# A change to a kernel

A Trainium2 kernel in raw Bass. Each change is traced through the code before it is run; then its result is given, and at the end why.

## The inputs

From the reference program:

~~~python
kernel_name = 'mk_prb_d2_jaxref_r8_4bf721'
~~~

The reference program's inputs, by name, type and shape:

~~~text
L0_attn_x: float32 [2, 1024, 512]
L0_attn_Wqkv: float32 [512, 384]
L0_attn_bqkv: float32 [384]
L0_attn_Wo: float32 [128, 512]
L0_attn_bo: float32 [512]
L0_ffn_W_res: float32 [16, 512]
L0_ffn_W_pre: float32 [4, 512]
L0_ffn_W_post: float32 [4, 512]
L0_ffn_H_res_base: float32 [4, 4]
L0_ffn_H_pre_base: float32 [4]
L0_ffn_H_post_base: float32 [4]
L0_ffn_gate: float32 [1]
L0_ffn_W_branch: float32 [128, 128]
L1_attn_Wq: float32 [4096, 512]
L1_attn_Wk_down: float32 [256, 512]
L1_attn_Wv_down: float32 [256, 512]
L1_attn_Wk_up: float32 [1024, 256]
L1_attn_Wv_up: float32 [1024, 256]
L1_attn_Wo: float32 [512, 4096]
L1_ffn_weight: float32 [512, 512]
L1_ffn_lora_A: float32 [8, 512, 16]
L1_ffn_lora_B: float32 [8, 16, 512]
L1_ffn_gw1: float32 [32, 512]
L1_ffn_gb1: float32 [32]
L1_ffn_ln_gamma: float32 [32]
L1_ffn_ln_beta: float32 [32]
L1_ffn_gw2: float32 [8, 32]
L1_ffn_gb2: float32 [8]
~~~

## The kernel

This version passes the check below. Parts that the changes do not touch are left out, as marked.

~~~python
from contextlib import ExitStack
import numpy as np
import concourse.bass as bass
from concourse import mybir
F32 = mybir.dt.float32
F32R = mybir.dt.float32r
BF16 = mybir.dt.bfloat16
ALU = mybir.AluOpType
ACT = mybir.ActivationFunctionType
AX = mybir.AxisListType
P = 128
B, S, HID = 2, 1024, 512
N = B * S
NT = N // P
TB = S // P
CH = HID // P
D = 128
LN_EPS = 1e-5
RMS_EPS = 1.1920929e-07
NS = 4
NZ = NS * NS
NLOG = NZ + 2 * NS
TAU = 0.1
# ... lines 24 to 29 stand in the diff
LATW = KV_HEADS * LAT
LC = LATW // P
KVW = KV_HEADS * D
EXP, TOPK, RANK = 8, 2, 16
GH = 4 * EXP
ALPHA = 1.0 / RANK
CAPACITY = int(3.0 * N / EXP)
SMALL0, SMALL1 = 3 + NLOG + HID, 2 * GH + EXP * GH + EXP + 1
SCALE = float(D) ** -0.5
MASKED = -1e30
class Shared:
# ... lines 41 to 45 left out
    def end_stage(self):
        while self.cleared:
            self.nc.release_semaphore(self.cleared.pop())
        self.nc.clear_and_free_semaphores(self.own)
# ... lines 50 to 56 stand in the diff
    def __init__(self, nc, kb, end):
        self.nc, self.at, self.end = nc, kb, end
    def __call__(self, name, shape, dt=F32):
        kb = self.at
        bytes_ = (2 if dt == BF16 else 4) * int(np.prod(shape[1:]))
        self.at += -(-bytes_ // 32) * 32 / 1024
        assert self.at <= self.end, (name, self.at, self.end)
        return placed(self.nc, name, kb, shape, dt)
def mm3(pe, out, terms, start=True, stop=True):
    n = len(terms)
    for i, (wh, wl, xh, xl) in enumerate(terms):
        pe.matmul(out, wh, xh, start=start and i == 0, stop=False)
        pe.matmul(out, wh, xl, start=False, stop=False)
        last = pe.matmul(out, wl, xh, start=False, stop=stop and i == n - 1)
    return last
def f32(ap):
    return ap.bitcast(F32)
def split_weights(pool, m, w_hi, w, k, n, ok):
# ... lines 75 to 80 stand in the diff
            return m.semaphore(name)
        xT0_h, xT0_l = placed(nc, "xT0_h", XT, [P, CH, N], F32R), placed(nc, "xT0_l", WQ, [P, CH, N], F32R)
        wqkv = m.xn0[:, NT - 3:NT, :].rearrange("p t c -> p (t c)").rearrange("p (c f) -> p c f", c=CH)
        weights = Column(nc, 162, 178)
        wqkv2_h, wqkv2_l = weights("wqkv2_h", [P, CH, 3 * D], F32R), weights("wqkv2_l", [P, CH, 3 * D], F32R)
# ... lines 86 to 115 stand in the diff
            for n in range(4):
                sp.dma_start(x1[:, TQ * n:TQ * n + TQ, :],
                             a["x"][512 * n:512 * n + 512, :]
                             .rearrange("(t p) c -> p t c", p=P)).then_inc(x_in[n], 16)
            sp.wait_ge(w_in, 16 * W_LOADS)
# ... lines 121 to 127 left out
        def _(pool):
            pool.memset(m.ident[:], 0.0).then_inc(const, 1)
            pool.memset(m.ones[:], 1.0).then_inc(const, 1)
            pool.memset(m.zero[:], 0.0).then_inc(const, 1)
            pool.memset(mhalf[:], -0.5).then_inc(const, 1)
# ... lines 133 to 205 stand in the diff
            act.dma_start(wqkv, a["w_qkv"]).then_inc(w_in, 16)
            act.dma_start(small[:], a["small0"]).then_inc(w_in, 16)
# ... lines 208 to 303 stand in the diff
        y = placed(nc, "y", 154, [P, NT, D])
        PT_SLOTS = 3
# ... lines 306 to 312 stand in the diff
        scaled, summed, factor_ok = ([sem(f"b_{n}{i}") for i in range(PARTS)] for n in ("scaled", "summed", "factor"))
        k_ok, factors, logs_ok, z_ok, mix_ok = sem("b_k"), sem("b_factors"), sem("b_logs"), sem("b_z"), sem("b_mix")
        xp_ok, xp_mm, xpT_ok, y_mm, y_ok = (sem("b_" + n) for n in ("xp", "xpmm", "xpT", "ymm", "y"))
        s_mm, smax, p_exp, p_inv = (sem("b_" + n) for n in ("smm", "smax", "pexp", "pinv"))
# ... lines 317 to 341 stand in the diff
            sp.dma_start(m.xn_s, xn[:, TB:NT, :]).then_inc(later, 16)
            sp.wait_ge(y_ok, 4)
            sp.dma_start(m.y_s, y[:, TB:NT, :]).then_inc(later, 16)
            sp.wait_ge(later, 32)
# ... lines 346 to 352 stand in the diff
                        for k in range(PARTS):
                            factor = wide_rows(part_of(row, k)) if half else wide_cols(part_of(col, k))
                            pool.wait_ge(factor_ok[k], it * 2 + (have + half))
                            pool.tensor_tensor(part_of(T, k), part_of(K, k), factor, ALU.mult).then_inc(scaled[k], 1)
        @block.vector
        def _(dve):
            done = 0
            def after(ins):
                nonlocal done
# ... lines 362 to 373 stand in the diff
                after(dve.tensor_reduce(rwm[:], pq, AX.X, ALU.max))
                after(dve.tensor_tensor(rw[:], pq, wide(rwm), ALU.subtract))
                assert done == RW_MAX
            def weights(_):
# ... lines 378 to 382 left out
            def gates(_):
                dve.wait_ge(gate_ok, 1)
                after(dve.tensor_scalar(gate[:, 1:2], gate[:, 1:2], 1.0, None, ALU.add))
                after(dve.reciprocal(gate[:, 2:3], gate[:, 1:2]))
# ... lines 387 to 399 stand in the diff
            def add_heads(t):
                dve.wait_ge(wo_mm, t + 1)
# ... lines 402 to 416 stand in the diff
                    dve.wait_ge(logs_ok, 2)
                    after(dve.tensor_tensor(Z[:], Z[:], wide_rows(lrow[:]), ALU.add))
                    dve.tensor_tensor(Z[:], Z[:], wide_cols(lcol[:]), ALU.add).then_inc(z_ok, 1)
                    for k in range(PARTS):
                        dve.memset(part_of(col, k), 1.0).then_inc(factor_ok[k], 1)
                for half in range(before, before + 2 * count):
                    for k in range(PARTS):
                        by = turned_part(part_of(T, k)) if half % 2 else part_of(T, k)
                        dve.wait_ge(scaled[k], half + 1)
                        dve.tensor_reduce(part_of(sm, k), by, AX.X, ALU.add).then_inc(summed[k], 1)
# ... lines 427 to 459 left out
            assert not between, (at, between)
            for n, t in enumerate(BY_ACT):
                dve.wait_ge(part_mm, (NS + 1) * (n + 1))
                dve.wait_ge(x1_ok, t + 1)
# ... lines 464 to 473 stand in the diff
            act.activation(rw[:], rw[:], ACT.Exp).then_inc(rw_exp, 1)
            def share(n):
                act.wait_ge(chain, RW_DONE)
                for k in range(UQ):
                    t = UQ * n + k
                    for j in range(NS):
                        act.activation(shares[:, k, j, :], xn[:, t, j * D:(j + 1) * D], ACT.Copy,
                                       scale=rw[:, t, 0, j:j + 1]).then_inc(xp_ok, 1)
# ... lines 482 to 493 left out
            for unit in range(UNITS + 1):
                for qt in range(UQ):
                    if unit:
                        if qt == 0:
                            take_y(unit - 1)
                        for j in TURNS[qt]:
                            n = TB * (unit - 1) + j
                            act.wait_ge(t_mm, n + 1)
                            if n >= PT_SLOTS:
                                act.wait_ge(pv_mm, n - PT_SLOTS + 1)
# ... lines 504 to 512 stand in the diff
                            act.activation(m.col1[:], m.lcol1[:], ACT.Exp)
                if unit:
                    act.wait_ge(pv_mm, TB * unit)
                    act.activation(oT[:], bank[6][:], ACT.Copy).then_inc(o_ok, 1)
                if unit < UNITS:
                    share(unit)
                if unit == 1:
                    logs()
                if unit < UNITS:
                    turn_xp(unit)
                if unit == 2:
                    act.wait_ge(m.ffn_in, 16 * 5)
                    for high, low in m.right[0][:-1]:
                        act.activation(high[:], f32(low[:]), ACT.Copy).then_inc(m.ffn_hi, 1)
# ... lines 527 to 539 left out
        def _(pe):
# ... lines 541 to 553 left out
            for unit in range(UNITS + 1):
                b, bp = unit * UQ // TB, (unit - 1) * UQ // TB
                for qt in range(UQ):
                    if unit < UNITS:
# ... lines 558 to 563 left out
                        last.then_inc(s_mm, 1)
                    if unit:
                        def turn(j):
# ... lines 567 to 569 left out
                            for k in range(UQ):
                                ins = pe.transpose(bank[n % 2][:, k * P:(k + 1) * P], probs[:, (unit - 1) % 2, k, j * P:(j + 1) * P], m.ident[:])
# ... lines 572 to 578 stand in the diff
                            pe.wait_ge(y_ok, unit)
                            turn(1)
                        for j in WEIGHS[qt]:
                            n = TB * (unit - 1) + j
                            pe.wait_ge(t_ok, n + 1)
                            if j == 0 and unit > 1:
                                pe.wait_ge(x1_ok, UQ * (unit - 1))
# ... lines 586 to 596 left out
                if unit < UNITS:
                    branch_in(unit)
            pe.wait_ge(p_exp, NT)
            for n, t in enumerate(BY_ACT):
# ... lines 601 to 607 stand in the diff
        def sem(name):
            return m.semaphore(f"c{b}_{name}")
        def at(name, kb, shape, dt=F32):
            return placed(nc, f"{name}{b}", kb, shape, dt)
        first, final = b == 0, b == B - 1
        TQ, HALVES = 4, 2
        x1 = m.acc[:, TB * b:TB * b + TB, :]
# ... lines 615 to 619 left out
        SLOTS = 4
        xn, st_kv = at("xn1", 162, [P, TB, HID]), at("kv_out", 162, [P, SLOTS, 2, 512], F32R)
# ... lines 622 to 624 left out
        col = Column(nc, 194, KEPT)
        sb = lambda name, shape, dt=F32: col(f"{name}{b}", shape, dt)
# ... lines 627 to 630 left out
        stat, mv = sb("st1", [P, TB, 6]), sb("mv1", [P, TB, 2])
        veps, rstd, mhalf = sb("veps1", [P, TB]), sb("rstd1", [P, TB]), sb("mhalf1", [P, TB])
        h, hs = sb("h", [P, TB, GH]), sb("hs", [P, TB, GH])
        hstat = sb("hstat", [P, 3, TB])
        gates, score, rev = sb("gates", [P, TB, EXP]), sb("score", [P, TB, EXP]), sb("rev", [P, TB, EXP])
        top, best, tg = sb("top", [P, TOPK, TB]), sb("best", [P, TB]), sb("tg", [P, TOPK, TB])
# ... lines 637 to 642 stand in the diff
        st_done, mv_done, var_eps, rstd_ok, xn_ok = sem("st"), sem("mv"), sem("var"), sem("rstd"), sem("xn")
        xT_mm, xT_hi, xT_lo = sem("xTmm"), sem("xThi"), sem("xTlo")
        h_mm, hT_ok, ht_mm, h_ok, lr_mm, lr_ok = (sem(n) for n in ("hmm", "hT", "htmm", "h", "lrmm", "lr"))
        main_mm, main_ok = sem("main"), sem("mainok")
        chain, hvar, hrstd, diff, ediff, cnt_mm = (sem(n) for n in ("chain", "hvar", "hrstd", "diff", "ediff", "cnt"))
# ... lines 648 to 660 left out
        @block.sync
# ... lines 662 to 667 stand in the diff
                for k, (high, low) in enumerate(RIGHT):
# ... lines 669 to 705 left out
        def _(pool):
# ... lines 707 to 712 left out
            for n in range(HALVES):
# ... lines 714 to 721 left out
                pool.tensor_tensor(rstd[:, cols], veps[:, cols], mhalf[:, cols], ALU.pow).then_inc(rstd_ok, 1)
            if first:
                for high, low in ((gw1_h, gw1_l), (la_h, la_l), (dn_h, dn_l), (lb_h, lb_l)):
                    split_low(high[:], low[:])
                for kv in range(2):
                    pool.wait_ge(p_in[kv], 16)
                    for c in range(LC):
                        for k in range(2):
                            ks = slice(512 * k, 512 * k + 512)
# ... lines 731 to 736 stand in the diff
            for c in range(CH):
                split_weights(pool, m, m.w_hi[b], m.wq[b], c, c + 1, m.wq_ok[b])
        def latent_parts(d, bk):
# ... lines 740 to 748 left out
            def stats(n):
                for t in range(TQ * n, TQ * n + TQ):
                    dve.bn_stats(stat[:, t, :], x1[:, t, :]).then_inc(st_done, 1)
                for t in range(TQ * n, TQ * n + TQ):
                    dve.wait_ge(st_done, t + 1)
                    dve.bn_aggr(mv[:, t, :], stat[:, t, :]).then_inc(mv_done, 1)
            def norm(t):
                dve.wait_ge(rstd_ok, t // TQ + 1)
                dve.wait_ge(mv_done, t // TQ * TQ + TQ)
                dve.tensor_scalar(xn[:, t, :], x1[:, t, :], mv[:, t, 0:1], rstd[:, t:t + 1], ALU.subtract,
                                  ALU.mult).then_inc(xn_ok, 1)
            def low_xT(t):
                dve.wait_ge(xT_hi, t + 1)
                cols = slice(t * P, t * P + P)
                dve.tensor_tensor(xT_l[:, :, cols], bank[t % 2][:].rearrange("p (c t) -> p c t", c=CH),
                                  f32(xT_h[:, :, cols]), ALU.subtract).then_inc(xT_lo, 1)
# ... lines 765 to 781 left out
            def after(ins):
                nonlocal steps
                steps += 1
                ins.then_inc(chain, 1)
                dve.wait_ge(chain, steps)
# ... lines 787 to 899 left out
            def high_xT(t):
                act.wait_ge(xT_mm, t + 1)
                act.activation(xT_h[:, :, t * P:t * P + P], bank[t % 2][:].rearrange("p (c t) -> p c t", c=CH),
                               ACT.Copy).then_inc(xT_hi, 1)
# ... lines 904 to 943 left out
            def turn_x(t):
                pe.wait_ge(xn_ok, t + 1)
                if t >= 2:
                    pe.wait_ge(xT_lo, t - 1)
                for c in range(CH):
                    last = pe.transpose(bank[t % 2][:, c * P:(c + 1) * P], xn[:, t, c * P:(c + 1) * P], m.ident[:])
                last.then_inc(xT_mm, 1)
# ... lines 951 to 1055 left out
def layer1_attention(nc, a, m, bank, bank2, out, b):
    with ExitStack() as ctx:
        def sem(name):
            return m.semaphore(f"{name}{b}")
# ... lines 1060 to 1062 left out
        def sb(name, shape, dt=F32):
            return named(f"{name}{b}", shape, dt)
# ... lines 1065 to 1069 left out
        probs = [sb("probs_even", [P, REP, S]), sb("probs_odd", [P, REP, S - P])]
# ... lines 1071 to 1075 left out
        nmax, rsum, rinv = (sb(n, [P, TB, REP]) for n in ("nmax", "rsum", "rinv"))
# ... lines 1077 to 1079 left out
        s_mm, s_max, p_exp, p_inv, p_ok, p_last = (sem("e_" + n) for n in ("s_mm", "s_max", "p_exp", "p_inv", "p_ok", "p_last"))
# ... lines 1081 to 1109 left out
        T_BANK, O_BANK, W_BANK = 4, 6, 7
        def w_bank(u):
            return bank[W_BANK if u < TB - 2 else T_BANK + u % 2]
        def q_bank(k, first=False):
# ... lines 1114 to 1324 left out
            def scaling(half):
                pool.wait_ge(factor_ok, factors(half))
                pool.tensor_tensor(T1, m.k1[:], over_rows(m.row1) if half % 2 else over_cols(m.col1), ALU.mult).then_inc(scaled, 1)
# ... lines 1328 to 1542 left out
def program(nc, a, out):
    with ExitStack() as ctx:
        psum = ctx.enter_context(nc.psum_tensor("psum", [P, 8 * 512], F32))
        bank = [psum[:, 512 * i:512 * i + 512] for i in range(8)]
        bank2 = [psum[:, 512 * i:512 * i + 1024] for i in range(7)]
        m = Shared(nc)
        m.acc = placed(nc, "acc", 0, [P, NT, HID])
        consts = Column(nc, 32, XT)
# ... lines 1551 to 1556 stand in the diff
        m.mix, m.rw = kept("mix", [P, NT, NS, NS]), kept("rw", [P, NT, 2, NS])
        m.k1, m.gate = kept("later_k", [P, TB, NS, NS]), kept("gate", [P, 4])
        m.lrow1, m.lcol1 = kept("later_lrow", [P, TB, NS]), kept("later_lcol", [P, TB, NS])
# ... lines 1560 to 1577 left out
        m.q0, m.k0, m.v0 = placed(nc, "q0", 130, [P, N]), placed(nc, "k0", 138, [P, N]), placed(nc, "v0", 146, [P, NT, D])
        m.logits = placed(nc, "logits", 194, [P, NT, NLOG])
# ... lines 1580 to 1648 left out
~~~

## The check

Each version is built for the chip and then run in the instruction-level simulator with its race detector on. The run must end, and the outputs must be finite and agree with the reference within bounds. A version can fail by a data race, a semaphore race, a deadlock, NaN or inf, wrong values, a read of memory that it has not written, or a refusal by the build. The simulator fills memory that was never written with NaN and refuses most reads of bytes that still belong to an earlier tile.

## Change 1, to the kernel above

~~~diff
--- before.py
+++ after.py
@@ -24,6 +24,7 @@
 SINKHORN_ITERS = 50
 SINKHORN_CHUNK = 25
 LATER_CHUNK = 20
+PARTS, EARLY_HALVES = 2, 32
 HEADS, KV_HEADS = 32, 8
 REP = HEADS // KV_HEADS
 LAT = D // 4
@@ -50,7 +51,7 @@
         self.cleared = [self.nc.alloc_semaphore(f"cleared{s.num}", s.num) for s in self.own]
         self.own = []
 BASE = 16512
-XT, WQ, WO, REST, KEPT = 34, 66, 82, 98, 204
+XT, WQ, WO, REST, SCALING, KEPT = 34, 66, 82, 98, 202, 204
 def placed(nc, name, kb, shape, dt=F32):
     return nc.alloc_sbuf_tensor_at(name, shape, dt, offset=BASE + int(kb * 1024))
 class Column:
@@ -75,6 +76,14 @@
     pool.tensor_tensor(w[:, 0, k, :], f32(w[:, 1, k, :]), m.zero[:].to_broadcast([P, w.shape[3]]), ALU.add).then_inc(w_hi, 1)
     pool.wait_ge(w_hi, n)
     pool.tensor_tensor(w[:, 1, k, :], f32(w[:, 1, k, :]), f32(w[:, 0, k, :]), ALU.subtract).then_inc(ok, 1)
+def turned_part(x):
+    return x.rearrange("p t i j -> p t j i")
+def part_of(x, k):
+    return x[:, k * (TB // PARTS):(k + 1) * (TB // PARTS)]
+def wide_rows(x):
+    return x.unsqueeze(3).to_broadcast([P, x.shape[1], NS, NS])
+def wide_cols(x):
+    return x.unsqueeze(2).to_broadcast([P, x.shape[1], NS, NS])
 def layer0_project(nc, a, m, bank):
     with ExitStack() as ctx:
         def sem(name):
@@ -86,30 +95,38 @@
         wlog, lgT = weights("wlog", [P, CH, P]), weights("lgT0", [NLOG, 512])
         logs = Column(nc, 190, 194)
         wlogT_h, wlogT_l = logs("wlogT_h", [P, CH, P], F32R), logs("wlogT_l", [P, CH, P], F32R)
-        sb = Column(nc, 196, 207.8)
+        sb = Column(nc, 196, SCALING)
         small = sb("small0", [P, SMALL0])
         bqkv, zbase, bo = small[:, 0:3], small[:, 3:3 + NLOG], small[:, 3 + NLOG:SMALL0]
         st = sb("st0", [P, NT, 6])
         mv = sb("mv0", [P, NT, 2])
         rstd = sb("rstd0", [P, NT])
-        ssq = sb("ssq0", [P, NT])
         rms = sb("rms0", [P, NT])
         tmpv = sb("tmpv0", [P, 2, NT])
         mhalf = sb("mhalf0", [P, NT])
-        junk = sb("junk0", [P, HID], BF16)
+        bq = sb("bq0", [P, 1])
         vT = sb("vT0", [P, 512])
         xn, x1 = m.xn0, m.acc
+        Z, K, T = m.sk_z, m.sk_k, m.mix
         x_in = [sem(f"a_x_in{n}") for n in range(4)]
-        w_in, const = sem("a_w_in"), sem("a_const")
+        w_in, const, bq_ok = sem("a_w_in"), sem("a_const"), sem("a_bq")
         st_done, mv_done, var_eps, rstd_ok, xn_ok = sem("a_st"), sem("a_mv"), sem("a_var"), sem("a_rstd"), sem("a_xn")
-        ssq_ok, rms_in, rms_ok = sem("a_ssq"), sem("a_rmsin"), sem("a_rms")
+        square, rms_ok, bo_ok = sem("a_square"), sem("a_rms"), sem("a_bo")
         wl_hi, wl_lo, wq_hi, wq_lo = sem("a_wlhi"), sem("a_wllo"), sem("a_wqhi"), sem("a_wqlo")
         xT_mm, xT_hi, xT_lo = sem("a_xTmm"), sem("a_xThi"), sem("a_xTlo")
-        job_mm, qk_ok = sem("a_jobmm"), sem("a_qk")
+        job_mm, lgj_mm, qk_ok = sem("a_jobmm"), sem("a_lgjmm"), sem("a_qk")
         vT_ok, lgT_ok = sem("a_vT"), sem("a_lgT")
         v_mm, v_ok, lg_mm, lg_ok = sem("a_vmm"), sem("a_v"), sem("a_lgmm"), sem("a_lg")
+        head_done, k_ok = sem("a_head"), sem("a_k")
+        scaled, summed, factor_ok = ([sem(f"a_{n}{i}") for i in range(PARTS)] for n in ("scaled", "summed", "factor"))
         TQ = 4
         W_LOADS = 3
+        HEAD = 5
+        RSTD_LATE = 6
+        def turn_bank(t):
+            return bank[(0, 1, 6, 7)[t % 4] if t < TB else t % 2]
+        def log_place(n):
+            return bank[4 if n < 2 else 7][:, (n % 2) * TQ * NLOG:(n % 2 + 1) * TQ * NLOG]
         block = ctx.enter_context(nc.Block())
         @block.sync
         def _(sp):
@@ -133,73 +150,126 @@
             pool.wait_ge(const, 4)
             pool.affine_select(out=m.ident[:], in_=m.ident[:], compare_op=ALU.not_equal, fill=1.0,
                                base=0, pattern=[[-1, P]], channel_multiplier=1).then_inc(const, 1)
+            def rstd_of(n):
+                cols = slice(TQ * n, TQ * n + TQ)
+                pool.wait_ge(mv_done, TQ * (n + 1))
+                pool.tensor_scalar(tmpv[:, 0, cols], mv[:, cols, 1], 1.0, LN_EPS, ALU.mult, ALU.add).then_inc(var_eps, 1)
+                pool.wait_ge(var_eps, n + 1)
+                pool.tensor_tensor(rstd[:, cols], tmpv[:, 0, cols], mhalf[:, cols], ALU.pow).then_inc(rstd_ok, 1)
+            def rms_of(half):
+                cols = slice(TB * half, TB * half + TB)
+                pool.wait_ge(rstd_ok, 2 * half + 2)
+                pool.tensor_tensor(tmpv[:, 1, cols], mv[:, cols, 1], rstd[:, cols], ALU.mult).then_inc(square, 1)
+                pool.wait_ge(square, 3 * half + 1)
+                pool.tensor_tensor(tmpv[:, 1, cols], tmpv[:, 1, cols], rstd[:, cols], ALU.mult).then_inc(square, 1)
+                pool.wait_ge(square, 3 * half + 2)
+                pool.tensor_scalar(tmpv[:, 1, cols], tmpv[:, 1, cols], 1.0, RMS_EPS, ALU.mult, ALU.add).then_inc(square, 1)
+                pool.wait_ge(square, 3 * half + 3)
+                pool.tensor_tensor(rms[:, cols], tmpv[:, 1, cols], mhalf[:, cols], ALU.pow).then_inc(rms_ok, 1)
+            def add_bo(t):
+                pool.tensor_tensor(x1[:, t, :], x1[:, t, :], bo, ALU.add).then_inc(bo_ok, 1)
+            rstd_of(0)
+            pool.wait_ge(w_in, 16 * W_LOADS)
+            pool.tensor_scalar(bq[:], bqkv[:, 0:1], SCALE, None, ALU.mult).then_inc(bq_ok, 1)
+            pool.wait_ge(xn_ok, TQ)
+            add_bo(0)
+            add_bo(1)
+            rstd_of(1)
+            pool.wait_ge(xn_ok, 2 * TQ)
             pool.wait_ge(wq_hi, 1)
             pool.tensor_tensor(wqkv2_l[:], wqkv, f32(wqkv2_h[:]), ALU.subtract).then_inc(wq_lo, 1)
-            def rms_of(n):
-                cols = slice(TQ * n, TQ * n + TQ)
-                pool.wait_ge(ssq_ok, TQ * (n + 1))
-                pool.tensor_scalar(tmpv[:, 1, cols], ssq[:, cols], 1.0 / HID, RMS_EPS, ALU.mult,
-                                   ALU.add).then_inc(rms_in, 1)
-                pool.wait_ge(rms_in, n + 1)
-                pool.tensor_tensor(rms[:, cols], tmpv[:, 1, cols], mhalf[:, cols], ALU.pow).then_inc(rms_ok, 1)
-            for n in range(4):
-                cols = slice(TQ * n, TQ * n + TQ)
-                pool.wait_ge(mv_done, TQ * (n + 1))
-                pool.tensor_scalar(tmpv[:, 0, cols], mv[:, cols, 1], 1.0, LN_EPS, ALU.mult,
-                                   ALU.add).then_inc(var_eps, 1)
-                pool.wait_ge(var_eps, n + 1)
-                pool.tensor_tensor(rstd[:, cols], tmpv[:, 0, cols], mhalf[:, cols], ALU.pow).then_inc(rstd_ok, 1)
-                if n:
-                    rms_of(n - 1)
-            rms_of(3)
-            pool.wait_ge(w_in, 16 * W_LOADS)
-            for t in range(NT):
-                pool.wait_ge(xn_ok, t + 1)
-                pool.tensor_tensor(x1[:, t, :], x1[:, t, :], bo, ALU.add)
+            rms_of(0)
+            add_bo(2)
+            rstd_of(2)
+            add_bo(3)
+            pool.wait_ge(k_ok, 1)
+            for half in range(EARLY_HALVES):
+                for k in range(PARTS):
+                    factor = wide_rows(part_of(m.sk_row, k)) if half % 2 else wide_cols(part_of(m.sk_col, k))
+                    pool.wait_ge(factor_ok[k], half + 1)
+                    pool.tensor_tensor(part_of(T, k), part_of(K, k), factor, ALU.mult).then_inc(scaled[k], 1)
+                if half == RSTD_LATE:
+                    rstd_of(3)
+                    rms_of(1)
         @block.vector
         def _(dve):
+            done = 0
+            def after(ins):
+                nonlocal done
+                done += 1
+                ins.then_inc(head_done, 1)
+                dve.wait_ge(head_done, done)
+            def stat(t):
+                dve.bn_stats(st[:, t, :], x1[:, t, :]).then_inc(st_done, 1)
+            def aggregate(n):
+                for t in range(TQ * n, TQ * n + TQ):
+                    dve.wait_ge(st_done, t + 1)
+                    dve.bn_aggr(mv[:, t, :], st[:, t, :]).then_inc(mv_done, 1)
             def stats(n):
                 dve.wait_ge(x_in[n], 16)
                 for t in range(TQ * n, TQ * n + TQ):
-                    dve.bn_stats(st[:, t, :], x1[:, t, :]).then_inc(st_done, 1)
-                for t in range(TQ * n, TQ * n + TQ):
-                    dve.wait_ge(st_done, t + 1)
-                    dve.bn_aggr(mv[:, t, :], st[:, t, :]).then_inc(mv_done, 1)
-            def norm(n):
-                dve.wait_ge(rstd_ok, n + 1)
-                if n == 3:
-                    dve.wait_ge(wq_lo, 1)
-                for t in range(TQ * n, TQ * n + TQ):
-                    if t == TQ * n:
-                        dve.wait_ge(mv_done, TQ * n + TQ)
-                    dve.tensor_scalar(xn[:, t, :], x1[:, t, :], mv[:, t, 0:1], rstd[:, t:t + 1], ALU.subtract,
-                                      ALU.mult).then_inc(xn_ok, 1)
-            def low_xT(n):
-                for t in range(TQ * n, TQ * n + TQ):
-                    dve.wait_ge(xT_hi, t + 1)
-                    cols = slice(t * P, t * P + P)
-                    dve.tensor_tensor(xT0_l[:, :, cols], bank[t % 2][:].rearrange("p (c t) -> p c t", c=CH),
-                                      f32(xT0_h[:, :, cols]), ALU.subtract).then_inc(xT_lo, 1)
+                    stat(t)
+                aggregate(n)
+            def norm(t):
+                if t % TQ == 0:
+                    dve.wait_ge(rstd_ok, t // TQ + 1)
+                    dve.wait_ge(mv_done, t + TQ)
+                    if t == 3 * TQ:
+                        dve.wait_ge(wq_lo, 1)
+                dve.tensor_scalar(xn[:, t, :], x1[:, t, :], mv[:, t, 0:1], rstd[:, t:t + 1], ALU.subtract,
+                                  ALU.mult).then_inc(xn_ok, 1)
+            def low_xT(t):
+                dve.wait_ge(xT_hi, t + 1)
+                cols = slice(t * P, t * P + P)
+                dve.tensor_tensor(xT0_l[:, :, cols], turn_bank(t)[:].rearrange("p (c t) -> p c t", c=CH),
+                                  f32(xT0_h[:, :, cols]), ALU.subtract).then_inc(xT_lo, 1)
             def post(n):
-                dve.wait_ge(rms_ok, n + 1)
+                dve.wait_ge(rms_ok, n // 2 + 1)
                 dve.wait_ge(lg_mm, n + 1)
                 for k in range(TQ):
                     t = TQ * n + k
-                    dve.scalar_tensor_tensor(out=m.logits[:, t, :], in0=bank[7][:, k * NLOG:(k + 1) * NLOG],
+                    dve.scalar_tensor_tensor(out=m.logits[:, t, :], in0=log_place(n)[:, k * NLOG:(k + 1) * NLOG],
                                              scalar=rms[:, t:t + 1], in1=zbase, op0=ALU.mult,
                                              op1=ALU.add).then_inc(lg_ok, 1)
             stats(0)
             dve.wait_ge(w_in, 16 * W_LOADS)
             dve.wait_ge(wl_hi, 1)
             dve.tensor_tensor(wlogT_l[:], wlog[:], f32(wlogT_h[:]), ALU.subtract).then_inc(wl_lo, 1)
-            for s in range(6):
-                if s < 3:
-                    stats(s + 1)
-                if s < 4:
-                    norm(s)
-                    low_xT(s)
-                if s >= 2:
-                    post(s - 2)
+            for t in range(TQ):
+                norm(t)
+            stats(1)
+            for t in range(TQ):
+                low_xT(t)
+            for t in range(TQ, TB):
+                norm(t)
+            for t in range(TQ, TB):
+                low_xT(t)
+            stats(2)
+            post(0)
+            post(1)
+            dve.wait_ge(lg_ok, TB)
+            after(dve.tensor_scalar(Z[:], m.logits[:, 0:TB, 0:NZ].rearrange("p t (i j) -> p t i j", i=NS), 1.0 / TAU, None, ALU.mult))
+            after(dve.tensor_reduce(m.sk_sum[:], Z[:], AX.X, ALU.max))
+            after(dve.tensor_tensor(Z[:], Z[:], wide_rows(m.sk_sum[:]), ALU.subtract))
+            after(dve.tensor_reduce(m.sk_lcol[:], turned_part(Z[:]), AX.X, ALU.max))
+            after(dve.tensor_tensor(Z[:], Z[:], wide_cols(m.sk_lcol[:]), ALU.subtract))
+            assert done == HEAD
+            for t in range(2 * TQ, 3 * TQ):
+                norm(t)
+            dve.wait_ge(x_in[3], 16)
+            between = {0: [(stat, 12)], 1: [(stat, 13)], 2: [(low_xT, 8)], 3: [(stat, 14)], 4: [(low_xT, 9), (stat, 15)], 5: [(aggregate, 3)],
+                       7: [(low_xT, 10)], 9: [(low_xT, 11)], 10: [(norm, 12)], 11: [(norm, 13)], 12: [(norm, 14)], 13: [(norm, 15)],
+                       14: [(low_xT, 12)], 15: [(low_xT, 13)], 17: [(post, 2)], 18: [(low_xT, 14)], 20: [(low_xT, 15)], 29: [(post, 3)]}
+            for half in range(EARLY_HALVES):
+                for k in range(PARTS):
+                    by = turned_part(part_of(T, k)) if half % 2 else part_of(T, k)
+                    dve.wait_ge(scaled[k], half + 1)
+                    dve.tensor_reduce(part_of(m.sk_sum, k), by, AX.X, ALU.add).then_inc(summed[k], 1)
+                    dve.wait_ge(summed[k], half + 1)
+                    dve.reciprocal(part_of(m.sk_col if half % 2 else m.sk_row, k), part_of(m.sk_sum, k)).then_inc(factor_ok[k], 1)
+                for step, t in between.pop(half, ()):
+                    step(t)
+            assert not between
         @block.scalar
         def _(act):
             act.dma_start(wlog[:], a["w_log"]).then_inc(w_in, 16)
@@ -208,96 +278,152 @@
             act.wait_ge(w_in, 16 * W_LOADS)
             act.activation(wlogT_h[:], wlog[:], ACT.Copy).then_inc(wl_hi, 1)
             act.activation(wqkv2_h[:], wqkv, ACT.Copy).then_inc(wq_hi, 1)
-            def high_xT(n):
-                for t in range(TQ * n, TQ * n + TQ):
+            def high_xT(*tiles):
+                for t in tiles:
                     act.wait_ge(xT_mm, t + 1)
-                    act.activation(xT0_h[:, :, t * P:t * P + P], bank[t % 2][:].rearrange("p (c t) -> p c t", c=CH),
+                    act.activation(xT0_h[:, :, t * P:t * P + P], turn_bank(t)[:].rearrange("p (c t) -> p c t", c=CH),
                                    ACT.Copy).then_inc(xT_hi, 1)
-                for t in range(TQ * n, TQ * n + TQ):
-                    act.wait_ge(xn_ok, t + 1)
-                    if t:
-                        act.wait_ge(ssq_ok, t)
-                    act.activation(junk[:], xn[:, t, :], ACT.Square, accum_out=ssq[:, t:t + 1]).then_inc(ssq_ok, 1)
-            def jobs(n):
-                cols = slice(512 * n, 512 * n + 512)
-                for k, h in enumerate((m.q0, m.k0)):
-                    act.wait_ge(job_mm, 4 * n + k + 1)
-                    act.activation(h[:, cols], bank[2 + k][:], ACT.Identity, bias=bqkv[:, k:k + 1]).then_inc(qk_ok, 1)
-                act.wait_ge(job_mm, 4 * n + 3)
+            def take_lg(n):
+                act.wait_ge(lgj_mm, n + 1)
+                if n:
+                    act.wait_ge(lg_mm, n)
+                act.activation(lgT[:], bank[5][0:NLOG, :], ACT.Copy).then_inc(lgT_ok, 1)
+            def take_q(n):
+                act.wait_ge(job_mm, 3 * n + 1)
+                if n == 0:
+                    act.wait_ge(bq_ok, 1)
+                act.activation(m.q0[:, 512 * n:512 * n + 512], bank[2][:], ACT.Identity, bias=bq[:, 0:1], scale=SCALE).then_inc(qk_ok, 1)
+            def take_k(n):
+                act.wait_ge(job_mm, 3 * n + 2)
+                act.activation(m.k0[:, 512 * n:512 * n + 512], bank[3][:], ACT.Identity, bias=bqkv[:, 1:2]).then_inc(qk_ok, 1)
+            def take_vT(n):
+                act.wait_ge(job_mm, 3 * n + 3)
                 if n:
                     act.wait_ge(v_mm, n)
                 act.activation(vT[:], bank[4][:], ACT.Identity, bias=bqkv[:, 2:3]).then_inc(vT_ok, 1)
-                act.wait_ge(job_mm, 4 * n + 4)
-                if n:
-                    act.wait_ge(lg_mm, n)
-                act.activation(lgT[:], bank[5][0:NLOG, :], ACT.Copy).then_inc(lgT_ok, 1)
-            def post(n):
+            def take_v(n):
                 act.wait_ge(v_mm, n + 1)
                 act.activation(m.v0[:, TQ * n:TQ * n + TQ, :], bank[6][:].rearrange("p (t d) -> p t d", t=TQ),
                                ACT.Copy).then_inc(v_ok, 1)
-            for s in range(6):
-                if s < 4:
-                    high_xT(s)
-                if 1 <= s <= 4:
-                    jobs(s - 1)
-                if s >= 2:
-                    post(s - 2)
+            high_xT(0, 1, 2, 3)
+            take_lg(0)
+            high_xT(4, 5, 6, 7)
+            take_lg(1)
+            act.wait_ge(head_done, HEAD)
+            act.activation(K[:], Z[:], ACT.Exp).then_inc(k_ok, 1)
+            for k in range(PARTS):
+                act.activation(part_of(m.sk_col, k), part_of(m.sk_lcol, k), ACT.Exp).then_inc(factor_ok[k], 1)
+            take_q(0)
+            high_xT(8)
+            take_k(0)
+            high_xT(9)
+            take_vT(0)
+            high_xT(10)
+            take_q(1)
+            high_xT(11)
+            take_k(1)
+            take_v(0)
+            take_vT(1)
+            high_xT(12)
+            take_lg(2)
+            high_xT(13)
+            take_v(1)
+            take_q(2)
+            high_xT(14)
+            take_k(2)
+            high_xT(15)
+            take_vT(2)
+            take_lg(3)
+            take_v(2)
+            take_q(3)
+            take_k(3)
+            take_vT(3)
+            take_v(3)
         @block.tensor
         def _(pe):
             pe.wait_ge(const, 5)
-            def turn_x(n):
-                for t in range(TQ * n, TQ * n + TQ):
+            def turn_x(*tiles):
+                for t in tiles:
                     pe.wait_ge(xn_ok, t + 1)
-                    if t >= 2:
-                        pe.wait_ge(xT_lo, t - 1)
+                    if t >= 4:
+                        pe.wait_ge(xT_lo, t - 3 if t < 10 else t - 1)
                     for c in range(CH):
-                        last = pe.transpose(bank[t % 2][:, c * P:(c + 1) * P], xn[:, t, c * P:(c + 1) * P], m.ident[:])
+                        last = pe.transpose(turn_bank(t)[:, c * P:(c + 1) * P], xn[:, t, c * P:(c + 1) * P], m.ident[:])
                     last.then_inc(xT_mm, 1)
-            def jobs(n):
+            def product(bk, wh, wl, out, n):
                 cols = slice(512 * n, 512 * n + 512)
                 pe.wait_ge(xT_lo, TQ * (n + 1))
-                if n == 0:
+                return mm3(pe, bk, [(wh[:, c, out], wl[:, c, out], xT0_h[:, c, cols], xT0_l[:, c, cols]) for c in range(CH)])
+            def logits(n):
+                if n:
+                    pe.wait_ge(lgT_ok, n)
+                else:
+                    pe.wait_ge(wl_lo, 1)
+                product(bank[5][:], wlogT_h, wlogT_l, slice(0, P), n).then_inc(lgj_mm, 1)
+            def job(n, k):
+                if n:
+                    pe.wait_ge((qk_ok, qk_ok, vT_ok)[k], (2 * n - 1, 2 * n, n)[k])
+                elif k == 2:
+                    pe.wait_ge(lg_ok, TB)
+                else:
                     pe.wait_ge(wq_lo, 1)
-                    pe.wait_ge(wl_lo, 1)
-                for k in range(4):
-                    if n:
-                        pe.wait_ge((qk_ok, qk_ok, vT_ok, lgT_ok)[k], (2 * n - 1, 2 * n, n, n)[k])
-                    wh, wl = (wqkv2_h, wqkv2_l) if k < 3 else (wlogT_h, wlogT_l)
-                    out = slice(k * D, k * D + D) if k < 3 else slice(0, P)
-                    mm3(pe, bank[2 + k][:], [(wh[:, c, out], wl[:, c, out], xT0_h[:, c, cols], xT0_l[:, c, cols])
-                                             for c in range(CH)]).then_inc(job_mm, 1)
-            def post(n):
+                product(bank[2 + k][:], wqkv2_h, wqkv2_l, slice(k * D, k * D + D), n).then_inc(job_mm, 1)
+            def turn_v(n):
                 pe.wait_ge(vT_ok, n + 1)
                 if n:
                     pe.wait_ge(v_ok, n)
                 for k in range(TQ):
                     last = pe.transpose(bank[6][:, k * D:k * D + D], vT[:, k * P:k * P + P], m.ident[:])
                 last.then_inc(v_mm, 1)
+            def turn_lg(n):
                 pe.wait_ge(lgT_ok, n + 1)
-                if n:
-                    pe.wait_ge(lg_ok, TQ * n)
                 for k in range(TQ):
-                    last = pe.transpose(bank[7][:, k * NLOG:(k + 1) * NLOG], lgT[:, k * P:k * P + P],
-                                        m.ident[0:NLOG, 0:NLOG])
+                    last = pe.transpose(log_place(n)[:, k * NLOG:(k + 1) * NLOG], lgT[:, k * P:k * P + P], m.ident[0:NLOG, 0:NLOG])
                 last.then_inc(lg_mm, 1)
-            for s in range(6):
-                if s < 4:
-                    turn_x(s)
-                if 1 <= s <= 4:
-                    jobs(s - 1)
-                if s >= 2:
-                    post(s - 2)
+            turn_x(0, 1, 2, 3)
+            logits(0)
+            turn_x(4, 5, 6, 7)
+            turn_lg(0)
+            logits(1)
+            turn_lg(1)
+            job(0, 0)
+            turn_x(8)
+            job(0, 1)
+            turn_x(9)
+            job(0, 2)
+            turn_x(10)
+            job(1, 0)
+            turn_x(11)
+            job(1, 1)
+            turn_v(0)
+            job(1, 2)
+            turn_x(12)
+            logits(2)
+            turn_x(13)
+            turn_v(1)
+            turn_lg(2)
+            job(2, 0)
+            turn_x(14)
+            job(2, 1)
+            turn_x(15)
+            job(2, 2)
+            logits(3)
+            turn_v(2)
+            turn_lg(3)
+            job(3, 0)
+            job(3, 1)
+            job(3, 2)
+            turn_v(3)
 def layer0_mix(nc, a, m, bank, bank2):
     with ExitStack() as ctx:
         def sem(name):
             return m.semaphore(name)
-        sb = Column(nc, 196, KEPT)
+        sb = Column(nc, 196, SCALING)
         UQ = 4
         UNITS = NT // UQ
-        PARTS = 2
-        Z, K = (sb(n, [P, TB, NS, NS]) for n in ("sk_z", "sk_k"))
+        Z, K = m.sk_z, m.sk_k
         T, rw, gate = m.mix, m.rw, m.gate
-        sm, row, col, lrow, lcol = (sb(n, [P, TB, NS]) for n in ("sk_s", "sk_row", "sk_col", "sk_lr", "sk_lc"))
+        sm, row, col, lrow, lcol = m.sk_sum, m.sk_row, m.sk_col, m.sk_lrow, m.sk_lcol
         rws, rwm = sb("rw_s", [P, NT, 2]), sb("rw_m", [P, NT, 2])
         probs = placed(nc, "probs0", XT, [P, 2, UQ, S])
         shares = placed(nc, "shares", WQ, [P, UQ, NS, D])
@@ -306,7 +432,8 @@
         turned = Column(nc, 162, 178)
         pT, oT = turned("pT0", [P, PT_SLOTS, 512]), turned("oT0", [P, 512])
         wbr, wo0 = turned("wbr", [P, D]), turned("wo0", [P, HID])
-        nmax, rsum, rinv = sb("nmax0", [P, NT, 2]), sb("rsum0", [P, NT]), sb("rinv0", [P, NT])
+        bo = sb("bo0", [1, HID])
+        nmax, rsum, rinv = sb("nmax0", [P, NT]), sb("rsum0", [P, NT]), sb("rinv0", [P, NT])
         xn, x1 = m.xn0, m.acc
         w_in, gate_in, gate_ok, later = sem("b_w_in"), sem("b_gate_in"), sem("b_gate"), sem("b_later")
         chain, rw_exp = sem("b_chain"), sem("b_rwexp")
@@ -317,25 +444,18 @@
         t_mm, t_ok, pv_mm = (sem("b_" + n) for n in ("tmm", "t", "pv"))
         o_ok, wo_mm, x1_ok, mixed = (sem("b_" + n) for n in ("o", "womm", "x1", "mixed"))
         part_ok, part_mm, added = sem("b_part"), sem("b_partmm"), sem("b_added")
-        HEAD, RW_MAX, RW_DONE, GATE, LATER_HEAD = 5, 7, 10, 13, 18
+        RW_MAX, RW_DONE, GATE, LATER_HEAD = 2, 5, 8, 13
         TURNS, WEIGHS = ((0, 1, 2), (3, 4), (5, 6), (7,)), ((0,), (1, 2), (3, 4), (5, 6, 7))
-        def turned_part(x):
-            return x.rearrange("p t i j -> p t j i")
-        def part_of(x, k):
-            return x[:, k * (TB // PARTS):(k + 1) * (TB // PARTS)]
-        def wide_rows(x):
-            return x.unsqueeze(3).to_broadcast([P, x.shape[1], NS, NS])
-        def wide_cols(x):
-            return x.unsqueeze(2).to_broadcast([P, x.shape[1], NS, NS])
-        FIRST_MAX, PER_UNIT = 4, 24
+        FIRST_MAX, PER_UNIT = 3, 17
         BY_ACT, SHARE_SLOTS = range(TB // 2, TB), UQ
-        CHUNKS = (SINKHORN_ITERS - SINKHORN_CHUNK, SINKHORN_CHUNK)
+        CHUNKS = (SINKHORN_ITERS - SINKHORN_CHUNK - EARLY_HALVES // 2, SINKHORN_CHUNK)
         block = ctx.enter_context(nc.Block())
         @block.sync
         def _(sp):
             sp.dma_start(gate[:, 0:1], a["gate"]).then_inc(gate_in, 16)
             sp.dma_start(wbr[:], a["w_branch"]).then_inc(w_in, 16)
             sp.dma_start(wo0[:], a["w_out0"]).then_inc(w_in, 16)
+            sp.dma_start(bo[:], a["small0"][0:1, 3 + NLOG:SMALL0]).then_inc(w_in, 16)
             sp.wait_ge(m.copied, 16 * m.COPIES)
             for (_, low), src in zip(m.right[0], (m.gw1_s, m.la_s, m.lb_s, m.wf_s, m.dn_s)):
                 sp.dma_start(f32(low[:]), src).then_inc(m.ffn_in, 16)
@@ -346,7 +466,8 @@
         @block.gpsimd
         def _(pool):
             for part, count in enumerate(CHUNKS):
-                pool.wait_ge(k_ok, part + 1)
+                if part:
+                    pool.wait_ge(k_ok, 1)
                 have = 2 * CHUNKS[0] * part + part + 1
                 with pool.Fori(0, count) as it:
                     for half in range(2):
@@ -362,12 +483,6 @@
                 done += 1
                 ins.then_inc(chain, 1)
                 dve.wait_ge(chain, done)
-            def head(z, tiles, row_max, col_max):
-                after(dve.tensor_scalar(z, m.logits[:, tiles, 0:NZ].rearrange("p t (i j) -> p t i j", i=NS), 1.0 / TAU, None, ALU.mult))
-                after(dve.tensor_reduce(row_max, z, AX.X, ALU.max))
-                after(dve.tensor_tensor(z, z, wide_rows(row_max), ALU.subtract))
-                after(dve.tensor_reduce(col_max, turned_part(z), AX.X, ALU.max))
-                after(dve.tensor_tensor(z, z, wide_cols(col_max), ALU.subtract))
             pq = m.logits[:, :, NZ:NLOG].rearrange("p t (k n) -> p t k n", k=2)
             wide = lambda x: x[:].unsqueeze(3).to_broadcast([P, NT, 2, NS])
             def weights_max(_):
@@ -387,13 +502,16 @@
                 after(dve.tensor_scalar(gate[:, 3:4], gate[:, 2:3], -1.0, 1.0, ALU.mult, ALU.add))
                 assert done == GATE
             def later_head(_):
-                head(m.z1[:], slice(TB, NT), m.sm1[:], m.lcol1[:])
+                z = m.z1[:]
+                after(dve.tensor_scalar(z, m.logits[:, TB:NT, 0:NZ].rearrange("p t (i j) -> p t i j", i=NS), 1.0 / TAU, None, ALU.mult))
+                after(dve.tensor_reduce(m.sm1[:], z, AX.X, ALU.max))
+                after(dve.tensor_tensor(z, z, wide_rows(m.sm1[:]), ALU.subtract))
+                after(dve.tensor_reduce(m.lcol1[:], turned_part(z), AX.X, ALU.max))
+                after(dve.tensor_tensor(z, z, wide_cols(m.lcol1[:]), ALU.subtract))
                 assert done == LATER_HEAD
             def maximum(t):
                 dve.wait_ge(s_mm, t + 1)
-                dve.tensor_reduce(nmax[:, t, 0:1], bank2[2 + 2 * (t % 2)], AX.X, ALU.max, negate=True).then_inc(smax, 1)
-                dve.wait_ge(smax, 2 * t + 1)
-                dve.tensor_scalar(nmax[:, t, 1:2], nmax[:, t, 0:1], SCALE, None, ALU.mult).then_inc(smax, 1)
+                dve.tensor_reduce(nmax[:, t:t + 1], bank2[2 + 2 * (t % 2)], AX.X, ALU.max, negate=True).then_inc(smax, 1)
             def invert(t):
                 dve.wait_ge(p_exp, t + 1)
                 dve.reciprocal(rinv[:, t:t + 1], rsum[:, t:t + 1]).then_inc(p_inv, 1)
@@ -402,15 +520,15 @@
                 dve.wait_ge(p_inv, t + 1)
                 dve.scalar_tensor_tensor(out=x1[:, t, :], in0=bank[7 - t % 2][:], scalar=rinv[:, t:t + 1], in1=x1[:, t, :],
                                          op0=ALU.mult, op1=ALU.add).then_inc(x1_ok, 1)
-            between = {2: [(weights_max, 0)], 5: [(weights, 0)], 7: [(gates, 0)], 9: [(later_head, 0)]}
+            between = {0: [(weights_max, 0)], 2: [(weights, 0)], 5: [(gates, 0)], 9: [(later_head, 0)]}
             for t in range(NT):
                 at = FIRST_MAX + PER_UNIT * (t // UQ)
                 k = t % UQ
                 between.setdefault(at + 4 * k, []).append((maximum, t))
                 between.setdefault(at + 4 * k + 3, []).append((invert, t))
                 between.setdefault(at + PER_UNIT + (14 if t // UQ < UNITS - 1 else 5) + k, []).append((add_heads, t))
-            head(Z[:], slice(0, TB), sm[:], lcol[:])
-            assert done == HEAD
+            for k in range(PARTS):
+                dve.sem_inc(factor_ok[k], 1)
             for part, count in enumerate(CHUNKS):
                 before = 2 * CHUNKS[0] * part
                 if part:
@@ -464,10 +582,6 @@
                 dve.tensor_tensor(x1[:, t, :], x1[:, t, :], bank[2 + n][:], ALU.add).then_inc(added, 1)
         @block.scalar
         def _(act):
-            act.wait_ge(chain, HEAD)
-            act.activation(K[:], Z[:], ACT.Exp).then_inc(k_ok, 1)
-            for k in range(PARTS):
-                act.activation(part_of(col, k), part_of(lcol, k), ACT.Exp).then_inc(factor_ok[k], 1)
             act.wait_ge(gate_in, 16)
             act.activation(gate[:, 1:2], gate[:, 0:1], ACT.Exp, scale=-1.0).then_inc(gate_ok, 1)
             act.wait_ge(chain, RW_MAX)
@@ -504,9 +618,9 @@
                             act.activation(pT[:, n % PT_SLOTS, :], bank[n % 2][:], ACT.Copy).then_inc(t_ok, 1)
                     if unit < UNITS:
                         t = UQ * unit + qt
-                        act.wait_ge(smax, 2 * t + 2)
-                        act.activation(probs[:, unit % 2, qt, :], bank2[2 + 2 * (t % 2)], ACT.Exp, bias=nmax[:, t, 1:2],
-                                       scale=SCALE, accum_out=rsum[:, t:t + 1]).then_inc(p_exp, 1)
+                        act.wait_ge(smax, t + 1)
+                        act.activation(probs[:, unit % 2, qt, :], bank2[2 + 2 * (t % 2)], ACT.Exp, bias=nmax[:, t:t + 1],
+                                       accum_out=rsum[:, t:t + 1]).then_inc(p_exp, 1)
                         if t == 1:
                             act.wait_ge(chain, LATER_HEAD)
                             act.activation(m.k1[:], m.z1[:], ACT.Exp)
@@ -572,7 +686,7 @@
                             ins.then_inc(t_mm, 1)
                         if qt == 0:
                             if unit == 1:
-                                pe.wait_ge(w_in, 32)
+                                pe.wait_ge(w_in, 48)
                             branch(unit - 1)
                             pe.wait_ge(p_exp, UQ * unit)
                             turn(0)
@@ -601,7 +715,9 @@
                 for j in range(NS + 1):
                     e = (NS + 1) * n + j
                     pe.wait_ge(part_ok, NS * (e + 1))
-                    pe.matmul(bank[2 + n][:], m.ident[:], shares[:, e % SHARE_SLOTS, :, :].rearrange("p i d -> p (i d)"), start=j == 0,
+                    if j == 0:
+                        pe.matmul(bank[2 + n][:], m.ones[0:1, :], bo[:], start=True, stop=False)
+                    pe.matmul(bank[2 + n][:], m.ident[:], shares[:, e % SHARE_SLOTS, :, :].rearrange("p i d -> p (i d)"), start=False,
                               stop=j == NS).then_inc(part_mm, 1)
 def layer1_inputs(nc, a, m, bank, b):
     with ExitStack() as ctx:
@@ -637,6 +753,8 @@
         allowed = sb("allowed", [P, TOPK, EXP])
         hT = sb("hT", [GH, 512])
         pick = m.pick[:, b]
+        if first:
+            bo, bo_in, bo_ok = sb("bo1", [P, HID]), sem("bo_in"), sem("bo_ok")
         w_in, const, w_lo, w_hi = sem("w_in"), sem("const"), sem("w_lo"), sem("w_hi")
         p_in = [sem(f"p_in{i}") for i in range(6)]
         parts_out = sem("parts_out")
@@ -662,6 +780,7 @@
         def _(sp):
             sp.dma_start(small[:], a["small1"]).then_inc(w_in, 16)
             if first:
+                sp.dma_start(bo[:], a["small0"][:, 3 + NLOG:SMALL0]).then_inc(bo_in, 16)
                 for kv in range(2):
                     sp.dma_start(f32(up_l[:, kv, :, :]), m.up_s[:, kv, :, :]).then_inc(p_in[kv], 16)
                 sp.wait_ge(w_lo, 8)
@@ -731,6 +850,9 @@
                             pool.tensor_tensor(up_h[:, kv, c, ks], f32(up_l[:, kv, c, ks]), m.zero[:].to_broadcast([P, 512]), ALU.add).then_inc(w_hi, 1)
                             pool.wait_ge(w_hi, 4 * kv + 2 * c + k + 1)
                             pool.tensor_tensor(up_l[:, kv, c, ks], f32(up_l[:, kv, c, ks]), f32(up_h[:, kv, c, ks]), ALU.subtract).then_inc(w_lo, 1)
+                pool.wait_ge(bo_in, 16)
+                for t in range(TB, NT):
+                    pool.tensor_tensor(m.acc[:, t, :], m.acc[:, t, :], bo[:], ALU.add).then_inc(bo_ok, 1)
             pool.wait_ge(hvar, 1)
             pool.tensor_tensor(hstat[:, 2, :], hstat[:, 1, :], mhalf[:], ALU.pow).then_inc(hrstd, 1)
             pool.wait_ge(m.wq_in[b], 16)
@@ -1551,6 +1673,9 @@
         m.ident, m.ones, m.zero = consts("ident", [P, P]), consts("ones", [P, P]), consts("zero", [P, 1])
         m.z1 = consts("later_z", [P, TB, NS, NS])
         m.sm1, m.row1, m.col1 = (consts(n, [P, TB, NS]) for n in ("later_sum", "later_row", "later_col"))
+        scaling = Column(nc, SCALING, KEPT)
+        m.sk_z, m.sk_k = (scaling(n, [P, TB, NS, NS]) for n in ("sk_z", "sk_k"))
+        m.sk_sum, m.sk_row, m.sk_col, m.sk_lrow, m.sk_lcol = (scaling(n, [P, TB, NS]) for n in ("sk_s", "sk_row", "sk_col", "sk_lr", "sk_lc"))
         kept = Column(nc, KEPT, 207.8)
         m.pick, m.counts = kept("pick", [P, B, TB, TOPK, EXP]), kept("counts", [P, B, TOPK * EXP])
         m.allowed = kept("allowed", [P, TOPK, EXP])
~~~

### Trace

**Step 1. The hunks in order.**
- Constants: `PARTS, EARLY_HALVES = 2, 32`; a new region `SCALING` at 202 KiB, ending at `KEPT` = 204.
- Helpers `turned_part`, `part_of`, `wide_rows`, `wide_cols` move to module level.
- `layer0_project`: new buffer `bq0`; `ssq0` and `junk0` removed; new semaphores; `turn_bank` uses banks 0, 1, 6, 7; `log_place` uses banks 4 and 7. Pool, Vector, Scalar and Tensor are reordered, with 32 scaling halves inside.
- `layer0_mix`: `sk_*` buffers shared, `bo0` row added, chain counts 2, 5, 8, 13, `FIRST_MAX, PER_UNIT = 3, 17`, a new `CHUNKS`, one `smax` increment per tile, `dve.sem_inc` on `factor_ok`, `w_in` 48, a bias matmul into banks 2 to 5.
- `layer1_inputs`: `bo1`, `bo_in`, `bo_ok`, and bias added to acc tiles 8 to 15.
- `program`: `m.sk_*` allocated in 202..204.

**Step 2. Space.** The `SCALING` column holds 2 × 512 + 5 × 128 = 1664 B of 2048. The project column from 196 to 202 has 6144 B: 2176 + 384 + 128 + 64 + 64 + 128 + 64 + 32 + 2048 = 5088. `logits` ends at 195.5. Both fit. The printed part of the layer 1 column is about 8.9 KiB of 10; some of its lines are left out, so its total cannot be formed.

**Step 3. The bias: is any tile added twice or missed?** Tiles 0..3 come from `add_bo`, after `xn_ok` 4 or 8, so the norm reads are complete. Tiles 4..7 are `BY_ACT`: `m.ones[0:1, :]` against `bo[:]` is a K=1 matmul with `start=True`, followed by five with `start=False`. `part_mm` still rises by 5 per tile. Tiles 8..15 are added in `layer1_inputs` with b = 0, after `bo_in` 16. The `bo0` load is the third `w_in` load, covered by `pe.wait_ge(w_in, 48)`. Each tile is added once.

**Step 4. Norms and the scale.** The mean of xn² is var·rstd², which the two multiplies on `tmpv[:, 1]` form. `square` reaches 1, 2, 3 for half 0 and 4, 5, 6 for half 1, matching the waits. q becomes SCALE·x + SCALE·bq, with `bq_ok` waited, so the exponent needs only the negated maximum. `smax` reaches t+1 per tile, and the Scalar wait is `t + 1`. The values agree.

**Step 5. Turn banks.** Tile 4 needs tile 0 read: `xT_lo` ≥ 1. Tile 8 in bank 0 follows tile 4 and waits for 5. Tile 9 follows tile 5 and waits for 6. Tile 10 follows tile 8 and waits for 9; tile 15 waits for 14, which covers tile 13. `turn_v(0)` in bank 6 follows a product that waits for `xT_lo` 8. Byte reuse is ordered.

**Step 6. Log banks.** `turn_lg(1)` writes bank 4 columns 96..191, with `pe.wait_ge(lgT_ok, 2)` only. `post(0)` reads bank 4 columns 0..95 after `lg_mm` 1. The old wait `lg_ok, TQ * n` is gone. Are the two ordered? After `xT_lo` 8, Vector goes on through `stats(2)` to `post(0)`, while Tensor does `logits(1)`, Scalar `take_lg(1)`, and Tensor `turn_lg(1)`; no link joins them. The bytes are disjoint, but the Trainium skill's PSUM page says two engines on one bank and quadrant at once collide even at disjoint columns. `post(2)` with `turn_lg(3)` in bank 7 has the same shape. This is a possible conflict, dependent on timing. `job(0, 2)`, which overlaps the bytes, is covered by `lg_ok` 8.

**Step 7. Do the early halves in the project stage finish?** `head_done` reaches 5, Scalar makes K and both parts of `sk_col`, and Pool waits for `k_ok` 1 and `factor_ok` 1. At half 5 Vector runs `aggregate(3)`, giving `mv_done` 16. Pool needs that after its half 6, in `rstd_of(3)`; Vector waits for Pool's half 7 only afterwards. `norm(12)` at half 10 finds `rstd_ok` 4. `low_xT(8)` at half 2 needs `turn_x(8)`, which stands after `job(0, 0)`, and all its feeders are earlier. `post(2)` at 17 needs `turn_lg(2)`, which stands after `logits(2)` with `xT_lo` 12, given at half 9. Tile 13 is lowered at half 15, tile 14 at 18, and tile 15 at 20. No cycle. The overwrite of `wqkv` in xn tiles 13..15 is closed by `wq_lo` at `norm(12)`.

**Step 8. Counts in the mix stage.** `CHUNKS` = (50 − 25 − 16, 25) = (9, 25). The first chunk has 18 halves. `factor_ok` starts at 1 from `sem_inc`, reaches 19, and then 20 with the restart memset; `have` for part 1 is 18 + 1 + 1 = 20. Pool's `k_ok` wait of 1 fits the one remaining exponent of K. Chain steps: weights_max 2, weights to 5, gates to 8, later_head to 13. The counts hold.

**Step 9. Does the shorter first chunk still meet Scalar's order?** Vector's maxima stand at 3 + 17·(t // 4) + 4·(t % 4): tiles 0..3 at 3, 7, 11, 15; tile 4 at 20; tile 7 at 32. Part 0 covers halves 0..17, so only four maxima are issued and `smax` = 4. At the start of part 1, before half 18, Vector executes `dve.wait_ge(logs_ok, 2)`.

Who raises `logs_ok`? Scalar, in `logs()`, whose body is left out; its call is printed: `if unit == 1: logs()`, after the whole qt loop of unit 1. In that loop, unit 1 with qt = 0 has t = 4 and runs `act.wait_ge(smax, t + 1)`, which needs 5. Only `maximum(4)` gives the fifth increment, and its key is 20.

**Step 10. Is there a way out of that cycle?** The only printed source of `smax` is `maximum`, and `between` is keyed on halves. The popping line is left out, but the old numbers fit that reading: tile 7 was at 4 + 24 + 12 = 40, below the old boundary of 50, so `smax`, then raised twice per tile, reached 16 before the wait. Now the boundary is 18 and tile 4 stands at 20. Vector waits for `logs_ok`, which Scalar reaches only after `smax` 8; Scalar waits for `smax` 5, which Vector reaches only after the boundary. Pool is in part 1, waiting for `k_ok`, which needs Z from Vector. Tensor waits for later exponents. Nothing else in the printed lines breaks it. The queues are in order, so this holds on every schedule.

**Step 11. Remaining places.** Later keys reach 79 against 68 halves; the old ones reached 108 against 100, so a left-out tail handles the excess. The `layer1_inputs` adds touch distinct tiles, and no printed line reads them in that block.

**Step 12. Weighing.** The bank 4 overlap of step 6 comes earlier in the program but depends on timing and on how disjoint columns are judged. The cycle of step 9 is certain: Scalar waits for `smax` 5 and Vector for `logs_ok` 2. The forecast is a run that stops in the mix stage, at the boundary between the two chunks.

Verdict before the run: it deadlocks (chance of passing: 6 in 100).

### Result

The version failed with a data race.

~~~text
PsumBankConflict: PSUM bank conflict (core 0): PE WRITE(psum) and the earlier DVE READ(psum) both use PSUM bank 4, partitions 0-31, and nothing orders them: the earlier instruction is DVE instruction #45 and engine PE is only synchronized with DVE instructions through #33.
Prior Instruction I-413 : DVE TensorScalarPtr out=[dt.float32@logits_77_set+72:[[384, 128], [1, 24]]] in=[dt.float32@psum_set+2120:[[4096, 128], [1, 24]], dt.float32@rms0_120_set+3:[[16, 128], [1, 1]], dt.float32@small0_116_set+3:[[539, 128], [1, 24]]] op0=AluOpType.mult reverse0=False op1=AluOpType.add reverse1=False apply_transpose=False is_tensor_scalar_addr=False is_scalar_tensor_tensor=True is_tensor_tensor_scan=False negate_second_output=False  update:S[a_lg]++1
Current Instruction I-913 :  PE Matmult wait:S[a_lgT]>=2 out=[dt.float32@psum_set+2144:[[4096, 128], [1, 24]]] in=[dt.float32@ident_50_set:[[128, 24], [1, 24]], dt.float32@lgT0_113_set:[[512, 24], [1, 128]]] start_tensor_calc=True stop_tensor_calc=True is_transpose=True tile_size=(32, 128) tile_position=(0, 0) 
~~~

## Trying a fix

Step 6 found it: PE #I-913 is `turn_lg(1)`'s write at psum 2144 after only `a_lgT` 2; DVE I-413 is `post(0)`'s read at 2120, same bank 4. Dropping `lg_ok, TQ * n` exposed them. Step 9's boundary cycle also needs `logs()` after unit 0.

~~~diff
--- before.py
+++ after.py
@@ -378,4 +378,6 @@
             def turn_lg(n):
                 pe.wait_ge(lgT_ok, n + 1)
+                if n:
+                    pe.wait_ge(lg_ok, TQ * n)
                 for k in range(TQ):
                     last = pe.transpose(log_place(n)[:, k * NLOG:(k + 1) * NLOG], lgT[:, k * P:k * P + P], m.ident[0:NLOG, 0:NLOG])
@@ -631,5 +633,5 @@
                 if unit < UNITS:
                     share(unit)
-                if unit == 1:
+                if unit == 0:
                     logs()
                 if unit < UNITS:
~~~

The restored wait puts every `post(n - 1)` read before `turn_lg(n)`; `post(0)` needs only `lg_mm` 1 and `rms_ok` 1, so no cycle forms. With `logs()` after unit 0, Scalar needs `smax` 4, and tile 3 has key 15, before boundary 18. The unprinted body of `logs()` likely waits only on the first chunk's factors and Z. That body and faults hidden behind the first message are the remaining risk. Chance of passing: 77 in 100.

The patched version passed the check.

The wait in `turn_lg(1)` makes the order that the message found missing, and the run that has it passes. At n = 2 and 3 it adds no order: `job(0, 2)` and `logits(3)` already give it. "needs only `lg_mm` 1 and `rms_ok` 1" leaves out `stats(2)`, which waits for `x_in[2]`. Moving `logs()` was not tested alone; its body was guessed at. The patched version was not run on a chip.

## Why change 1 failed

The rule comes from the message and the PSUM page of the Trainium skill: two engines in one bank and quadrant need an order, even at disjoint columns. Before the change the groups shared bank 7 behind `pe.wait_ge(lg_ok, TQ * n)`. That page measures wrong read data and status 1004 when such accesses overlap, so a run on a chip can go wrong when the two accesses meet in time. No chip run is shown.

The trace in hindsight. Step 6 found the exact pair and the missing link. The error is there, where the conflict is called "dependent on timing", and in step 12, which repeated this and ranked it below the cycle. It was assumed that the check needs the two accesses to coincide. The message objects because "nothing orders them", and an unordered bank pair in the project stage is met before anything in the mix stage.

Step 6 was wrong that `post(2)` with `turn_lg(3)` has the same shape. `logits(3)`, which stands before `turn_lg(3)`, waits for `xT_lo` 16, and `low_xT(15)` gives that at half 20, after `post(2)` at half 17. That pair was already ordered in the failing version.

Step 2 gives about 8.9 KiB for the printed part of the layer 1 column. The printed declarations come to 7584 B, about 7.4 KiB. The conflict does not turn on this.

The cycle of steps 9 and 10 was never shown by a run, and it rests on left-out lines that run the work in `between`. The failing version stopped at the bank conflict, and the patched version has `logs()` after unit 0. The pass fits the cycle but does not prove it.

To carry over. When a change packs two groups that were formerly separated by a wait into disjoint columns of one PSUM bank, check that accesses by different engines to one bank and quadrant are ordered; here the restored wait puts the second group's TensorE write after VectorE's read of the first. A write and a read of this kind that nothing orders are a failure in the race detector whatever the likely timing, so rank the pair by its place in the program.
